# A change to a kernel

A Trainium2 kernel in raw Bass. Each change is traced through the code before it is run; then its result is given, and at the end why.

## The inputs

From the reference program:

~~~python
kernel_name = 'mk_xattn_ffn_d1_seqx_r4_b34ea5'
~~~

The reference program's inputs, by name, type and shape:

~~~text
x: float32 [8, 256, 256]
ctx_1024: float32 [8, 77, 256]
L0_xattn_ln_gamma: float32 [256]
L0_xattn_ln_beta: float32 [256]
L0_xattn_w_q: float32 [256, 1024]
L0_xattn_w_kv: float32 [256, 2048]
L0_xattn_w_out: float32 [1024, 256]
L0_xattn_b_out: float32 [256]
L0_xattn_gate: float32 [1]
L0_ffn_w_gate: int32 [768, 256]
L0_ffn_w_up: int32 [768, 256]
L0_ffn_w_down: int32 [256, 768]
~~~

## The kernel

This version passes the check below. Parts that the changes do not touch are left out, as marked.

~~~python
from contextlib import ExitStack
import concourse.bass as bass
from concourse import mybir
F32 = mybir.dt.float32
F32R = mybir.dt.float32r
I32 = mybir.dt.int32
ACT = mybir.ActivationFunctionType
ALU = mybir.AluOpType
AXIS_X = mybir.AxisListType.X
P = 128
BANK = 512
HEADS = 16
EPS = 1e-5
RSQRT_SEED = 0x5F3759DF
HOISTED = 2
MISC_BANKS = (6, 7, 3)
SCORE_BANKS = (0, 1, 2)
LAST_BANKS = (1, 2, 4, 5, 0, 7)
LAST_X1T_BANKS = (0, 6)
LAST_DOWN_BANKS = (3, 6)
PE_ORDER = "T0 S2 T1 X1T S3 V0 XT G0 G1 G2 T2 G3 S0 T3 G4 G5 V1 S1 O0 O1 D0 D1".split()
# ... lines 22 to 40 stand in the diff
EXACT = 4096.0
QUANT = 1.0 / 127.0
def xattn_ffn_kernel(nc, x, ctx_in, ln_gamma, ln_beta, w_q, w_kv, w_out, b_out, gate,
                     w_gate, w_up, w_down, out):
    B, S, D = x.shape
    K = ctx_in.shape[1]
    INNER = w_q.shape[1]
    DH = INNER // HEADS
    HID = w_gate.shape[0]
    DC = D // P
    NT = S // P
    IC = INNER // P
    FC = HID // P
    HK = HEADS * K
    HG = HEADS // 2
    HB = HG // 2
    CR = B * K
    RC = (CR + P - 1) // P
    HALF = B // 2
    HC = HALF * K
    SCALE = DH ** -0.5
    NU = 2 * NT
    GK = HG * K
    BK = HB * K
    Q = NT * P
    WP = 4
    WK_AT = (0, 1, 2, 4, 6, IC)
    VS = 4
    LN_STEPS = 2 + 9
# ... lines 70 to 75 left out
    whole, weights_in, parts_in, before_loop = ExitStack(), ExitStack(), ExitStack(), ExitStack()
    with whole:
        def sem(name):
            return whole.enter_context(nc.semaphore(name))
        def sb(name, shape, dt=F32, where=whole):
            return where.enter_context(nc.sbuf_tensor(name, shape, dt))
# ... lines 82 to 109 left out
        wg = sb("wg", [P, DC, HID], F32R)
        wu = sb("wu", [P, DC, HID], F32R)
        wd = sb("wd", [P, FC, D], F32R)
        with parts_in:
            ctx_raw = sb("ctx_raw", [P, RC, D], where=parts_in)
            wk_raw = sb("wk_raw", [P, DC, INNER], where=parts_in)
            wk_hi = sb("wk_hi", [P, DC, INNER], F32R, where=parts_in)
            wk_lo = sb("wk_lo", [P, DC, INNER], F32R, where=parts_in)
            wq_raw = sb("wq_raw", [P, DC, INNER], where=parts_in)
        t_all = sb("t_all", [P, DC, B, HK])
        with before_loop:
# ... lines 121 to 127 left out
            ct_hi = sb("ct_hi", [P, DC, CR], F32R, where=before_loop)
            ct_lo = sb("ct_lo", [P, DC, CR], F32R, where=before_loop)
# ... lines 130 to 146 left out
            wd_t = sb("wd_t", [P, FC, D], where=raw_read)
        h_hi = sb("h_hi", [P, FC, Q], F32R)
        h_lo = sb("h_lo", [P, FC, Q], F32R)
# ... lines 150 to 164 left out
        ps = whole.enter_context(nc.psum_tensor("ps", [P, 8, BANK], F32))
        ps_p = ps[:, 4:6, :]
        s_in = {n: sem(f"in_{n}") for n in "wq wv wo wg wu wd small".split()}
# ... lines 168 to 170 left out
        s_vrow = [sem(f"v_rows_{r}_stored") for r in range(RC)]
        s_ident0, s_ident = sem("ident_zeroed"), sem("ident_ready")
        s_job = sem("job_done")
        s_act, s_dve = sem("job_copied_by_act"), sem("job_copied_by_dve")
        s_wkh, s_wkl = sem("wk_hi_ready"), sem("wk_lo_ready")
        s_wvh, s_wvl = sem("wv_hi_ready"), sem("wv_lo_ready")
        s_woh, s_wol = sem("wo_hi_ready"), sem("wo_lo_ready")
        s_float = [sem(f"{n}_made_float") for n in ("wg", "wu", "wd")]
        s_large = [sem(f"largest_of_{n}") for n in ("wg", "wu", "wd")]
        s_row, s_rows = sem("largest_of_a_partition"), sem("largest_of_partitions_transposed")
        s_flag = sem("inexact_flag_step")
        s_wf = [sem(f"{n}_in_place") for n in ("wg", "wu", "wd")]
# ... lines 183 to 186 left out
        xt_done, x2t_done, gu_done = sem("xt_done"), sem("x2t_done"), sem("gu_done")
        down_done, proj_done = sem("down_done"), sem("proj_done")
        max_done, sub_done, sum_done, rec_done = sem("max_done"), sem("sub_done"), sem("sum_done"), sem("rec_done")
        olo_done, x2lo_done, gated, hid_done = sem("olo_done"), sem("x2lo_done"), sem("gated"), sem("hid_done")
# ... lines 191 to 193 left out
        xhat_done, y_done = sem("xhat_done"), sem("y_done")
        exp_done, pt_copied, ohi_done = sem("exp_done"), sem("pt_copied"), sem("ohi_done")
        thi_done, tanh_done, hhi_done = sem("thi_done"), sem("tanh_done"), sem("hhi_done")
        x2hi_done, xn_done, xnhi_done = sem("x2hi_done"), sem("xn_done"), sem("xnhi_done")
        probs_done, tlo_done, hlo_done = sem("probs_done"), sem("tlo_done"), sem("hlo_done")
        xres_biased, xnlo_done = sem("xres_biased"), sem("xnlo_done")
        shared = [n for n in PE_ORDER if n in ("X1T", "XT", "G0", "G1", "G2", "G3", "G4", "G5", "D0", "D1", "O0", "O1")]
        bank = {n: MISC_BANKS[i % len(MISC_BANKS)] for i, n in enumerate(shared)}
        def last_user(b, name):
            at = shared.index(name) - len(MISC_BANKS)
# ... lines 204 to 229 left out
        first_v = len(jobs)
        jobs += [("v", r, n) for r in range(RC) for n in range(2)]
        last_v = len(jobs) - 1
# ... lines 233 to 237 left out
        def banks_of(n):
# ... lines 239 to 241 left out
            if j[0] == "k":
                at = 2 * ((j[1] + 1) % 3)
# ... lines 244 to 246 left out
            if j[0] == "t":
                at = 2 * ((n - first_t) % 4)
                return [at, at + 1]
            if j[0] == "v":
                at = V_BANKS[n - first_v]
# ... lines 252 to 262 left out
        by_act = {n: i + 1 for i, n in enumerate(act_jobs)}
        by_dve = {n: i + 1 for i, n in enumerate(dve_jobs)}
        holder, before = {}, []
# ... lines 266 to 268 left out
        def evacuated(eng, n):
            if n in by_act:
                eng.wait_ge(s_act, by_act[n])
            if n in by_dve:
                eng.wait_ge(s_dve, by_dve[n])
# ... lines 274 to 277 left out
        def score_bank(b, u, r):
            return SCORE_BANKS[(2 * NU * b + 2 * u + r) % len(SCORE_BANKS)]
        def last(b):
            return isinstance(b, int) and b == B
        def hid_of(b, f):
            return t_all[:, 0, f, 0:Q] if last(b) else hid[:, f % 2, :]
        def tanh_of(b, f):
            return t_all[:, 1, f, 0:Q] if last(b) else tanh_g[:, f % 2, :]
        def gate_up_psum(b, f):
# ... lines 287 to 294 stand in the diff
            return ps[:, LAST_X1T_BANKS[t], 0:DC * P].rearrange("p (c q) -> p c q", c=DC)
        def rows(r):
            return min(P, CR - r * P)
        def psum_of(n):
            j, b = jobs[n], banks_of(n)[0]
            if j[0] == "ctx":
                return ps[:, b, 0:DC * P].rearrange("p (c r) -> p c r", c=DC)[:, :, 0:rows(j[1])]
            if j[0] == "v":
                return ps[0:rows(j[1]), b, :]
            if j[0] == "k":
                return ps[:, b:b + 2, 0:HC]
            if j[0] == "t":
                return ps[:, b:b + 2, 0:HC].rearrange("p e (b k) -> p e b k", k=K)
            return ps[:, b, :].rearrange("p (c r) -> p c r", c=2)
# ... lines 309 to 322 left out
        def parts(n):
            j = jobs[n]
            if j[0] == "ctx":
                cols = slice(j[1] * P, j[1] * P + rows(j[1]))
# ... lines 327 to 359 left out
        def body(order, stages, b, now=True, ffn=True, nxt=True, later=()):
# ... lines 361 to 376 left out
        def other_rounds(order, stages, later=()):
# ... lines 378 to 382 left out
        def _(sp):
            def weights_in_place(i):
                if i == 1:
                    sp.wait_ge(s_wol, 1)
                if i == 2:
                    sp.wait_ge(s_ln, 2 * X_STEPS)
                for f in range(FC // 2):
                    evacuated(sp, first_f + i * FC // 2 + f)
                sp.dma_start((wg, wu, wd)[i][:].bitcast(F32), (wg_t, wu_t, wd_t)[i][:]).then_inc(s_wf[i], 16)
            def load_res(b):
                if isinstance(b, int) and b == 0:
                    sp.wait_ge(s_job, last_v + 1)
                if isinstance(b, int) and b == 1:
                    sp.wait_ge(s_wf[0], 16)
# ... lines 397 to 399 left out
            def load_ln(n):
                if n < B:
                    sp.wait_ge(xhat_done, NT * n)
                    sp.dma_start(x_ln[:], x_dram[:, n]).then_inc(xln_in, 16)
            def store(b):
                if last(b):
                    for t in range(NT):
                        sp.wait_ge(y_done, NT * (b - 1) + t + 1)
                        sp.dma_start(out_dram[:, b - 1, t], residual_of(b, 1)[:, t]).then_inc(y_out, 16)
                    return
                sp.wait_ge(y_done, NT * b)
                sp.dma_start(out_dram[:, b - 1], residual_of(b, 1)).then_inc(y_out, 16)
            def load_v(n):
                if isinstance(n, int) and n == 1:
                    weights_in_place(0)
                    weights_in_place(1)
                    for s in s_vrow:
# ... lines 417 to 424 stand in the diff
            for i in range(WP):
                cols = slice(i * INNER // WP, (i + 1) * INNER // WP)
                sp.dma_start(wk_raw[:, :, cols], w_kv_rows[:, :, cols]).then_inc(s_wk[i], 16)
                if i == 0:
                    sp.dma_start(ctx_raw[:, CTX_FIRST:RC - 1, :], whole_rows[:, CTX_FIRST:RC - 1, :]).then_inc(s_ctx[1], 16)
                    sp.dma_start(ctx_raw[0:rows(RC - 1), RC - 1, :], ctx_rows[(RC - 1) * P:CR, :]).then_inc(s_ctx[1], 16)
# ... lines 431 to 437 left out
            for name, raw, w in (("wg", wg_raw, w_gate), ("wu", wu_raw, w_up), ("wd", wd_raw, w_down)):
# ... lines 439 to 445 left out
            sp.dma_start(bias[:], b_out.rearrange("(a n) -> a n", a=1).to_broadcast([P, D])).then_inc(s_in["small"], 16)
# ... lines 447 to 451 left out
            load_ln(1)
            for r in range(RC):
                for n in range(2):
                    evacuated(sp, first_v + 2 * r + n)
                sp.dma_start(v_scratch[r * P:r * P + rows(r), :],
                             v_out[0:rows(r), v_slot(r), :]).then_inc(s_vrow[r], 16)
# ... lines 458 to 464 stand in the diff
            body(SP_ORDER, stages, B, now=False, nxt=False)
            sp.wait_ge(y_out, 16 * (B - 1 + NT))
        @block.tensor
        def _(pe):
            mm = nc.tensor.matmul
            def job(n):
                j = jobs[n]
                kind = j[0]
                for m in before[n]:
                    evacuated(pe, m)
# ... lines 475 to 477 left out
                o = psum_of(n)
                if kind == "ctx":
                    m = rows(j[1])
                    if j[1] in (0, CTX_FIRST):
                        pe.wait_ge(*((s_ctx[0], 16) if j[1] == 0 else (s_ctx[1], 32)))
                    for c in range(DC):
# ... lines 484 to 500 stand in the diff
                    for a in range(2):
                        i = 2 * j[1] + a
                        for c in range(DC):
                            ins = nc.tensor.transpose(o[:, a, c * P:(c + 1) * P],
                                                      wq_raw[:, c, i * P:(i + 1) * P], ident[:])
                if kind == "t":
                    i, half, c = j[1:]
                    if half == 0 and c == 0:
                        evacuated(pe, jobs.index(("k", i)))
                        evacuated(pe, jobs.index(("wq", i // 2)))
                    cols = slice(half * HC, (half + 1) * HC)
                    ws = slice(c * P, (c + 1) * P)
                    terms = ((wqt_hi, kt_hi), (wqt_lo, kt_hi), (wqt_hi, kt_lo))
                    for at, (w, k) in enumerate(terms):
                        for e in range(2):
                            ds = slice(e * DH, (e + 1) * DH)
                            ins = mm(ps[:, banks_of(n)[e], 0:HC], w[ds, i, ws], k[ds, i, cols],
                                     start=at == 0, stop=at == len(terms) - 1)
                if kind == "v":
                    if n == first_v:
                        pe.wait_ge(s_wvl, 1)
                    cols = slice(j[2] * BANK, (j[2] + 1) * BANK)
                    rs = slice(j[1] * P, j[1] * P + rows(j[1]))
                    for c in range(DC):
                        mm(o, ct_hi[:, c, rs], wv_hi[:, c, cols], start=c == 0, stop=False)
                        mm(o, ct_hi[:, c, rs], wv_lo[:, c, cols], start=False, stop=False)
                        ins = mm(o, ct_lo[:, c, rs], wv_hi[:, c, cols], start=False, stop=c == DC - 1)
                if kind in ("wg", "wu", "wd"):
# ... lines 529 to 533 left out
                    for a in range(2):
                        for c in range(2):
                            if kind == "wd":
                                f = 2 * j[1] + a
                                ins = nc.tensor.transpose(o[:, a, c * P:(c + 1) * P],
                                                          wd_raw[:, c, f * P:(f + 1) * P], ident[:])
                            else:
                                raw = wg_raw if kind == "wg" else wu_raw
                                ins = nc.tensor.transpose(o[:, c, a * P:(a + 1) * P],
                                                          raw[:, 2 * j[1] + a, c * P:(c + 1) * P], ident[:])
                ins.then_inc(s_job, 1)
# ... lines 545 to 547 left out
            def transpose_largest():
                pe.wait_ge(s_row, 1)
                pe.wait_ge(xn_done, DC)
                nc.tensor.transpose(ps[0:1, bank["XT"], 0:P], largest_row[:], ident[:]).then_inc(s_rows, 1)
            pe.wait_ge(s_ident, 1)
            warm_up(7, WARM_UP[0])
            for n in range(first_v):
                job(n)
                if n == RC - 1:
                    warm_up(7, WARM_UP[1])
            def claim(b, name):
                if isinstance(b, int) and b < 0:
                    return
                user = last_user(b, name)
                if user:
                    pe.wait_ge(*user)
            def scores(b, u):
                g, t = divmod(u, NT)
                if u == 0:
                    pe.wait_ge(xnhi_done, b + 1)
# ... lines 568 to 576 stand in the diff
                    wait(pe, sub_done, 2 * NU * b + 2 * u + r + 1 - len(SCORE_BANKS))
                    cols = slice((g * HG + r * HB) * K, (g * HG + (r + 1) * HB) * K)
                    for c in range(DC):
                        mm(o, xn_hi[:, c, qs], t_hi[:, c, cols], start=c == 0, stop=False)
                    if t == 0 and r == 0:
                        pe.wait_ge(tlo_done, 2 * b + g + 1)
                    for c in range(DC):
                        mm(o, xn_hi[:, c, qs], t_lo[:, c, cols], start=False, stop=False)
                    if u == 0 and r == 0:
                        pe.wait_ge(xnlo_done, b + 1)
                    for c in range(DC):
                        ins = mm(o, xn_lo[:, c, qs], t_hi[:, c, cols], start=False, stop=c == DC - 1)
                    ins.then_inc(scores_done, 1)
            def transpose_probs(b, g, t):
# ... lines 591 to 598 stand in the diff
                        wait(pe, olo_done, NU * b + 2 * g + m - 1)
                    else:
                        pe.wait_ge(pt_copied, 8 * b + 4 * g + m - 1)
                    for h in range(HB):
                        hh = q * HB + h
                        ins = nc.tensor.transpose(ps_p[0:K, m % 2, h * P:(h + 1) * P],
                                                  probs[:, u, hh * K:(hh + 1) * K], ident[:])
                    ins.then_inc(pt_done, 1)
            def values(b, g):
# ... lines 608 to 610 left out
                for i in range(2):
                    for pair in range(2):
                        for e in range(2):
                            h = 4 * i + 2 * pair + e
                            gh = g * HG + h
                            ins = mm(ps_p[e * DH:(e + 1) * DH, i, pair * Q:(pair + 1) * Q],
                                     v[:, gh * DH:(gh + 1) * DH], pt[:, h, :], start=True, stop=True)
                    ins.then_inc(pv_done, 1)
            def transpose_x(n):
# ... lines 620 to 625 left out
                for c in range(DC):
                    for t in range(NT):
                        ins = nc.tensor.transpose(ps[:, bank["XT"], c * Q + t * P:c * Q + (t + 1) * P],
                                                  x_hat[:, t, c * P:(c + 1) * P], ident[:])
                ins.then_inc(xt_done, 1)
            def transpose_x1(b):
                pe.wait_ge(x1hat_done, NT * b)
                for c in range(DC):
                    for t in range(NT):
                        ins = nc.tensor.transpose(ps[:, bank["X1T"], c * Q + t * P:c * Q + (t + 1) * P],
                                                  x1_hat[:, t, c * P:(c + 1) * P], ident[:])
                ins.then_inc(x2t_done, 1)
            def transpose_x1_tile(t):
# ... lines 639 to 641 left out
                for c in range(DC):
                    ins = nc.tensor.transpose(x1t_psum(t)[:, c, :], x1_hat[:, t, c * P:(c + 1) * P], ident[:])
                ins.then_inc(x2t_done, 1)
            def whole(ap, general):
                return ap.bitcast(F32) if general else ap
            def gate_up(b, f, general):
                if f == 0:
                    pe.wait_ge(s_wf[0], 16)
                    pe.wait_ge(s_wf[1], 16)
                    pe.wait_ge(x2hi_done, b)
                claim(b, f"G{f}")
                fs = slice(f * P, (f + 1) * P)
                o = gate_up_psum(b, f)
                for w, at in ((wg, 0), (wu, Q)):
                    for x2 in (x2_hi, x2_lo):
                        if f == 0 and at == 0 and x2 is x2_lo:
                            pe.wait_ge(x2lo_done, b)
                        for c in range(DC):
# ... lines 660 to 692 stand in the diff
                claim(b, f"D{t}")
                o = ps[:, bank[f"D{t}"], 0:D]
                ts = slice(t * P, (t + 1) * P)
                for f in range(FC):
                    if t == 0:
                        pe.wait_ge(hhi_done, FC * (b - 1) + f + 1)
                    mm(o, whole(h_hi[:, f, ts], general), whole(wd[:, f, :], general), start=f == 0, stop=False)
                    if t == 0:
                        pe.wait_ge(hlo_done, FC * (b - 1) + f + 1)
                    ins = mm(o, whole(h_lo[:, f, ts], general), whole(wd[:, f, :], general), start=False, stop=f == FC - 1)
                ins.then_inc(down_done, 1)
            def project(b, t):
                if isinstance(b, int) and b == 0 and t == 0:
                    pe.wait_ge(s_wol, 1)
                claim(b, f"O{t}")
                o = ps[:, bank[f"O{t}"], 0:D]
                ts = slice(t * P, (t + 1) * P)
                for i in range(IC):
                    if t == 0 and i % 2 == 0:
                        pe.wait_ge(ohi_done, NU * b + i // 2 + 1)
                    mm(o, o_hi[:, i, ts], wo_hi[:, i, :], start=i == 0, stop=False)
                    mm(o, o_hi[:, i, ts], wo_lo[:, i, :], start=False, stop=False)
                    if t == 0 and i % 2 == 0:
                        pe.wait_ge(olo_done, NU * b + i // 2 + 1)
                    ins = mm(o, o_lo[:, i, ts], wo_hi[:, i, :], start=False, stop=i == IC - 1)
                ins.then_inc(proj_done, 1)
            def stages_of(general):
                stages = {"X1T": ("ffn", transpose_x1), "XT": ("next", transpose_x)}
                for u in range(NU):
                    stages[f"S{u}"] = ("next" if u < HOISTED else "now", scores, u)
                    stages[f"T{u}"] = ("now", transpose_probs, u // NT, u % NT)
                for t in range(NT):
                    stages[f"V{t}"] = ("now", values, t)
                    stages[f"D{t}"] = ("ffn", down, t, general)
                    stages[f"O{t}"] = ("now", project, t)
                for f in range(FC):
                    stages[f"G{f}"] = ("ffn", gate_up, f, general)
# ... lines 730 to 738 stand in the diff
            pe.wait_ge(s_flag, 2)
            inexact_here = pe.value_load(inexact[0:1, 0:1])
            with pe.If(inexact_here > 0):
                first_round(PE_ORDER, stages_of(True))
                other_rounds(PE_ORDER, stages_of(True), PE_END)
                finish(PE_END, stages_of(True))
            with pe.Else():
                first_round(PE_ORDER, stages_of(False))
                other_rounds(PE_ORDER, stages_of(False), PE_END)
                finish(PE_END, stages_of(False))
        @block.scalar
        def _(act):
            def copy(n):
                act.wait_ge(s_job, n + 1)
                if n < first_t:
                    for part in parts(n):
                        ins = nc.scalar.copy(part[1], part[0])
                    ins.then_inc(s_act, 1)
                else:
                    if jobs[n][0] == "v" and jobs[n][1] == VS:
                        act.wait_ge(s_vrow[v_slot(VS)], 16)
                    nc.scalar.copy(target(n), psum_of(n)).then_inc(s_act, 1)
            def wk_part(i):
                cols = slice(WK_AT[i] * P, WK_AT[i + 1] * P)
                act.wait_ge(s_wk[WK_AT[i] * WP // IC], 16)
                nc.scalar.copy(wk_hi[:, :, cols], wk_raw[:, :, cols]).then_inc(s_wkh, 1)
            def wout_hi():
                act.wait_ge(s_in["wo"], 16)
                act.wait_ge(s_job, last_v + 1)
                nc.scalar.copy(wo_hi[:], wo_raw[:]).then_inc(s_woh, 1)
# ... lines 769 to 777 left out
            def tanh_of_gate():
                act.wait_ge(s_in["small"], 64)
                nc.scalar.activation(tgate[:], tgate[:], ACT.Tanh).then_inc(s_tgate, 1)
            def exponentials(b, u):
                act.wait_ge(sub_done, 2 * (NU * b + u + 1))
                nc.scalar.activation(probs[:, u, :], probs[:, u, :], ACT.Exp, scale=SCALE).then_inc(exp_done, 1)
# ... lines 784 to 807 left out
            def split_t(n, g):
                if isinstance(n, int) and n == 0:
                    act.wait_ge(s_job, last_t + 1)
                    act.wait_ge(s_dve, max(by_dve[m] for m in by_dve if m <= last_t))
                    act.wait_ge(s_act, max(by_act[m] for m in by_act if m <= last_t))
# ... lines 813 to 817 left out
            def affine_x(n):
                act.wait_ge(xt_done, n + 1)
                if isinstance(n, int) and n == 0:
                    act.wait_ge(s_in["small"], 64)
                if not (isinstance(n, int) and n == 0):
                    act.wait_ge(xnhi_done, n)
                    act.wait_ge(xnlo_done, n)
                for c in range(DC):
                    nc.scalar.activation(xn[:, c, :], ps[:, bank["XT"], c * Q:(c + 1) * Q], ACT.Identity,
                                         scale=gamma[:, c:c + 1], bias=beta[:, c:c + 1]).then_inc(xn_done, 1)
                act.wait_ge(xn_done, DC * (n + 1))
                if not (isinstance(n, int) and n == 0):
                    act.wait_ge(scores_done, 2 * NU * n)
                nc.scalar.copy(xn_hi[:], xn[:]).then_inc(xnhi_done, 1)
            def split_x2(b):
                act.wait_ge(x2t_done, b)
                nc.scalar.copy(x2_hi[:], ps[:, bank["X1T"], :].rearrange("p (c q) -> p c q", c=DC)).then_inc(x2hi_done, 1)
# ... lines 835 to 850 stand in the diff
            def split_h(b, f):
                act.wait_ge(hid_done, FC * (b - 1) + f + 1)
                nc.scalar.copy(h_hi[:, f, :], hid_of(b, f)).then_inc(hhi_done, 1)
            stages = {"X1": ("ffn", split_x2), "X": ("next", affine_x),
                      "Ta": ("next", split_t, 0), "Tb": ("next", split_t, 1)}
            for u in range(NU):
                stages[f"E{u}"] = ("next" if u < HOISTED else "now", exponentials, u)
                stages[f"C{u}"] = ("now", copy_pt, u // NT, u % NT)
            for g in range(2):
                stages[f"O{g}"] = ("now", copy_o, g)
            for f in range(FC):
                stages[f"t{f}"] = ("ffn", tanh, f)
# ... lines 863 to 871 stand in the diff
            other_rounds(ACT_ORDER, stages, ACT_END)
            finish(ACT_END, stages)
        @block.gpsimd
        def _(pool):
            nc.gpsimd.memset(ident[:], 0.0).then_inc(s_ident0, 1)
            pool.wait_ge(s_ident0, 1)
# ... lines 878 to 881 left out
            for i in range(len(WK_AT) - 1):
                cols = slice(WK_AT[i] * P, WK_AT[i + 1] * P)
                pool.wait_ge(s_wkh, i + 1)
                nc.gpsimd.tensor_tensor(wk_lo[:, :, cols], wk_raw[:, :, cols], wk_hi[:, :, cols].bitcast(F32),
                                        ALU.subtract).then_inc(s_wkl, 1)
# ... lines 887 to 889 left out
            nc.gpsimd.tensor_tensor(wv_lo, wv_raw[:], wv_hi.bitcast(F32), ALU.subtract).then_inc(s_wvl, 1)
            steps = [0]
            def step(ins):
                steps[0] += 1
                ins.then_inc(s_ln, 1)
                if steps[0] % X_STEPS > 0:
                    pool.wait_ge(s_ln, steps[0])
            def x_scales(first, end):
                pool.wait_ge(consts_set, 3)
                pool.wait_ge(s_aggr, NT * end)
                at = slice(NT * first, NT * end)
# ... lines 901 to 908 left out
            def wout_lo():
                pool.wait_ge(s_woh, 1)
                nc.gpsimd.tensor_tensor(wo_lo[:], wo_raw[:], wo_hi[:].bitcast(F32), ALU.subtract).then_inc(s_wol, 1)
            def normalise(b, u):
                pool.wait_ge(rec_done, NU * b + u + 1)
                p = probs[:, u, :].rearrange("p (h k) -> p h k", k=K)
                nc.gpsimd.tensor_tensor(p, p, total[:, u, :].unsqueeze(2).to_broadcast([P, HG, K]),
                                        ALU.mult).then_inc(probs_done, 1)
            def split_t(n, g):
                pool.wait_ge(thi_done, 2 * n + g + 1)
                cols = slice(g * GK, (g + 1) * GK)
                nc.gpsimd.tensor_tensor(t_lo[:, :, cols], t_all[:, :, n, cols], t_hi[:, :, cols].bitcast(F32),
                                        ALU.subtract).then_inc(tlo_done, 1)
            def split_xn(n):
                pool.wait_ge(xnhi_done, n + 1)
                nc.gpsimd.tensor_tensor(xn_lo[:], xn[:], xn_hi[:].bitcast(F32), ALU.subtract).then_inc(xnlo_done, 1)
            def split_h(b, f):
# ... lines 926 to 935 stand in the diff
                pool.wait_ge(xres_in, 16 * (b + 1))
                nc.gpsimd.tensor_tensor(residual_of(b), residual_of(b), bias[:].unsqueeze(1).to_broadcast([P, NT, D]),
                                        ALU.add).then_inc(xres_biased, 1)
            stages = {"Ta": ("next", split_t, 0), "Tb": ("next", split_t, 1), "B": ("now", bias_x),
                      "X": ("next", split_xn)}
            for u in range(NU):
# ... lines 942 to 949 stand in the diff
                stages[f"F{i}"] = ("start", to_float, i)
            start(POOL_START, stages)
            first_round(POOL_ORDER, stages)
            other_rounds(POOL_ORDER, stages, POOL_END)
            finish(POOL_END, stages)
        @block.vector
        def _(dve):
            def copy(n):
                dve.wait_ge(s_job, n + 1)
                if n < first_t:
                    dve.wait_ge(s_act, by_act[n])
                    for psum, hi, lo in parts(n):
                        ins = nc.vector.tensor_tensor(lo, psum, hi.bitcast(F32), ALU.subtract)
                    ins.then_inc(s_dve, 1)
                else:
                    nc.vector.tensor_copy(target(n), psum_of(n)).then_inc(s_dve, 1)
# ... lines 966 to 979 left out
            def gated_bias():
                dve.wait_ge(s_tgate, 1)
                nc.vector.tensor_scalar(bias[:], bias[:], tgate[:, 0:1], None, ALU.mult).then_inc(s_bias, 1)
# ... lines 983 to 991 left out
            def exactness():
                dve.wait_ge(s_rows, 1)
                nc.vector.reduce_max(largest_of_all[:], ps[0:1, bank["XT"], 0:P], AXIS_X).then_inc(s_flag, 1)
# ... lines 995 to 1002 left out
            def maxima(b, u):
                half = 2 * (NU * b + u)
                psum = [ps[:, score_bank(b, u, r), 0:BK].rearrange("p (h k) -> p h k", k=K) for r in range(2)]
                heads = [slice(r * HB, (r + 1) * HB) for r in range(2)]
                for r in range(2):
# ... lines 1008 to 1010 left out
                    nc.vector.reduce_max(top[:, u, heads[r]], psum[r], AXIS_X).then_inc(max_done, 1)
                if b > 0:
                    dve.wait_ge(pt_done, 8 * (b - 1) + 2 * (u + 1))
                for r in range(2):
                    dve.wait_ge(max_done, half + r + 1)
                    nc.vector.tensor_tensor(
                        probs[:, u, r * BK:(r + 1) * BK].rearrange("p (h k) -> p h k", k=K), psum[r],
                        top[:, u, heads[r]].unsqueeze(2).to_broadcast([P, HB, K]),
                        ALU.subtract).then_inc(sub_done, 1)
# ... lines 1020 to 1027 left out
            def split_o(b, g):
                for i in range(2):
# ... lines 1030 to 1033 left out
                    nc.vector.tensor_tensor(o_lo[:, 2 * n:2 * n + 2, :],
                                            ps_p[:, i, :].rearrange("p (i q) -> p i q", i=2),
                                            o_hi[:, 2 * n:2 * n + 2, :].bitcast(F32), ALU.subtract).then_inc(olo_done, 1)
            def split_x2(b):
                dve.wait_ge(x2hi_done, b)
                nc.vector.tensor_tensor(x2_lo[:], ps[:, bank["X1T"], :].rearrange("p (c q) -> p c q", c=DC),
                                        x2_hi[:].bitcast(F32), ALU.subtract).then_inc(x2lo_done, 1)
# ... lines 1041 to 1047 stand in the diff
                dve.wait_ge(gated, n + 1)
                nc.vector.tensor_tensor(hid_of(b, f), hid_of(b, f), gate_up_psum(b, f)[:, Q:2 * Q],
                                        ALU.mult).then_inc(hid_done, 1)
            def normalise_x(n):
                if n in (0, FIRST_X):
                    dve.wait_ge(s_ln, X_STEPS if n == 0 else 2 * X_STEPS)
                dve.wait_ge(xln_in, 16 * (n + 1))
                if not (isinstance(n, int) and n == 0):
                    dve.wait_ge(xt_done, n)
                for t in range(NT):
                    col = NT * n + t
                    at = slice(col, col + 1) if isinstance(n, int) else bass.ds(col, 1)
                    nc.vector.tensor_scalar(x_hat[:, t, :], x_ln[:, t, :], mean1[:, at], rstd1[:, at],
                                            ALU.subtract, ALU.mult).then_inc(xhat_done, 1)
            def result(b, t):
                dve.wait_ge(down_done, NT * (b - 1) + t + 1)
                x1 = residual_of(b, 1)[:, t, :]
                nc.vector.scalar_tensor_tensor(x1, down_psum(b, t), 0.5 * QUANT ** 3, x1, ALU.mult, ALU.add).then_inc(y_done, 1)
            def residual(b, t):
# ... lines 1067 to 1070 left out
                nc.vector.scalar_tensor_tensor(x1, ps[:, bank[f"O{t}"], 0:D], tgate[:, 0:1], x1,
                                               ALU.mult, ALU.add).then_inc(x1_done, 1)
# ... lines 1073 to 1082 left out
            def norm_scale(b):
                dve.wait_ge(aggr_done, NT * (b + 1))
                done = [LN_STEPS * b]
                def step(ins):
                    done[0] += 1
                    ins.then_inc(ln_step, 1)
                    if done[0] < LN_STEPS * (b + 1):
                        dve.wait_ge(ln_step, done[0])
# ... lines 1091 to 1098 left out
            def normalise_x1(b):
                dve.wait_ge(ln_step, LN_STEPS * (b + 1))
                for t in range(NT):
                    nc.vector.tensor_scalar(x1_hat[:, t, :], residual_of(b)[:, t, :], mv[:, t, 0:1], rstd[:, t:t + 1],
                                            ALU.subtract, ALU.mult).then_inc(x1hat_done, 1)
            def scale_step_tile(t, i):
                col = slice(t, t + 1)
                done = LN_STEPS * (B - 1 + t)
# ... lines 1107 to 1110 left out
                if i == 1:
                    dve.wait_ge(aggr_done, NT * (B - 1) + t + 1)
                    nc.vector.tensor_scalar(var_eps[:, col], mv[:, col, 1], EPS, None, ALU.add).then_inc(ln_step, 1)
                    return
                dve.wait_ge(ln_step, done + i - 1)
                if i == 2:
                    nc.vector.tensor_scalar(rstd[:, col].bitcast(I32), var_eps[:, col].bitcast(I32), -0.5, RSQRT_SEED,
                                            ALU.mult, ALU.add).then_inc(ln_step, 1)
                elif i % 3 == 0:
                    nc.vector.tensor_tensor(tmp[:, col], rstd[:, col], rstd[:, col], ALU.mult).then_inc(ln_step, 1)
                elif i % 3 == 1:
                    nc.vector.scalar_tensor_tensor(tmp[:, col], tmp[:, col], -0.5, var_eps[:, col], ALU.mult,
                                                   ALU.mult).then_inc(ln_step, 1)
                else:
                    nc.vector.scalar_tensor_tensor(rstd[:, col], tmp[:, col], 1.5, rstd[:, col], ALU.add,
                                                   ALU.mult).then_inc(ln_step, 1)
            def normalise_x1_tile(t):
                dve.wait_ge(ln_step, LN_STEPS * (B + t))
                nc.vector.tensor_scalar(x1_hat[:, t, :], residual_of(B, 1)[:, t, :], mv[:, t, 0:1], rstd[:, t:t + 1],
                                        ALU.subtract, ALU.mult).then_inc(x1hat_done, 1)
            def split_x2_tile(t):
# ... lines 1132 to 1145 stand in the diff
                stages[f"M{u}"] = ("next" if u < HOISTED else "now", maxima, u)
                stages[f"Z{u}"] = ("next" if u < HOISTED else "now", sums, u)
            for t in range(NT):
                stages[f"O{t}"] = ("now", split_o, t)
                stages[f"Y{t}"] = ("ffn", result, t)
                stages[f"R{t}"] = ("now", residual, t)
            for f in range(FC):
                stages[f"H{f}"] = ("ffn", hidden, f)
            for t in range(NT):
                name = "ab"[t]
                stages["l" + name] = ("start", normalise_x1_tile, t)
                stages["x" + name] = ("start", split_x2_tile, t)
# ... lines 1158 to 1165 stand in the diff
            stages["job"] = copy
            for i in range(3):
                stages[f"B{i}"] = ("start", largest_weight, i)
            stages["BC"], stages["BR"] = ("start", largest_of_partition), ("start", exactness)
            stages["fill"] = lambda name: copy(copied_at[name]) if name in copied_at else None
            start(DVE_START, stages)
            first_round(DVE_ORDER, stages)
            other_rounds(DVE_ORDER, stages, DVE_END)
            finish(DVE_END, stages)
# ... lines 1175 to 1191 left out
~~~

## The check

Each version is built for the chip and then run in the instruction-level simulator with its race detector on. The run must end, and the outputs must be finite and agree with the reference within bounds. A version can fail by a data race, a semaphore race, a deadlock, NaN or inf, wrong values, a read of memory that it has not written, or a refusal by the build. The simulator fills memory that was never written with NaN and refuses most reads of bytes that still belong to an earlier tile. The race detector takes semaphore waits and drains, with what follows from them, as order. Queue order serves between TensorE's matmuls and transposes, except in the row-tile case below; on another engine it does not order a compute instruction's write after an earlier compute instruction's read, whatever the distance. It also counts as data races, when nothing orders them, two engines on one PSUM bank and 32-partition quadrant, reads included; two matmuls from different row tiles of one tiling mode into one bank and quadrant; and two Pool instructions in which different Q7 cores both read or both write the same 16 partitions, the cores being counted from each operand's start partition. A wait on an engine's compute instruction covers its earlier compute instructions. Most reads of SBUF or PSUM bytes last written under another tensor's name are refused, padding included.

## Change 1, to the kernel above

~~~diff
--- before.py
+++ after.py
@@ -22,19 +22,19 @@
 DVE_ORDER = "LN1 M2 LN Z2 X1 M3 O0 H0 Z3 H1 H2 M0 H3 H4 O1 Z0 H5 M1 R0 Z1 R1 AG Y0 Y1".split()
 ACT_ORDER = "Ta C0 C1 E2 X1 O0 X WO t0 t1 E3 t2 h0 C2 Tb t3 h1 C3 h2 t4 E0 h3 O1 h4 t5 h5 E1".split()
 POOL_ORDER = "P2 Ta X h0 P3 B WO h1 h2 h3 h4 Tb P0 h5 P1 XS2".split()
-SP_ORDER = "RES V LN OUT".split()
-PE_END = "O0.7 O1.7 xa D0.7 ga0 ga1 ga2 ga3 ga4 ga5 xb D1.7 gb0 gb1 gb2 gb3 gb4 gb5 da db".split()
-ACT_END = "xa ta0 ta1 ha0 ta2 ha1 ta3 ha2 ta4 ha3 ta5 xb ha4 tb0 ha5 tb1 hb0 tb2 hb1 tb3 hb2 tb4 hb3 tb5 hb4 hb5".split()
-DVE_END = ("R0.7 na0 na1 na2 na3 na4 na5 na6 na7 na8 na9 na10 na11 la R1.7 xa nb0 nb1 nb2 Y0.7 nb3 nb4 Ha0 nb5 nb6 Ha1 nb7 nb8 Ha2 "
-           "nb9 nb10 nb11 lb Ha3 Ha4 xb Ha5 Hb0 Y1.7 Hb1 Hb2 Hb3 Hb4 Hb5 ya yb").split()
-POOL_END = "ha0 ha1 ha2 ha3 ha4 ha5 hb0 hb1 hb2 hb3 hb4 hb5".split()
+SP_ORDER = "RES V LN WD OUT".split()
+PE_END = "O0.7 O1.7 xa D0.7 xb D1.7 g0 g1 g2 g3 g4 g5 d".split()
+ACT_END = "xa xb t0.8 t1.8 h0.8 t2.8 h1.8 t3.8 h2.8 t4.8 h3.8 t5.8 h4.8 h5.8".split()
+DVE_END = ("R0.7 na0 na1 na2 na3 na4 na5 na6 na7 na8 na9 na10 na11 la R1.7 nb0 nb1 nb2 xa nb3 nb4 nb5 nb6 nb7 nb8 nb9 nb10 nb11 lb "
+           "Y0.7 xb Y1.7 H0.8 H1.8 H2.8 H3.8 H4.8 H5.8 ya yb").split()
+POOL_END = "h0.8 h1.8 h2.8 h3.8 h4.8 h5.8".split()
 PE_START = "v0 XT v1 v2 v3 S0 v4 FL S1 v5 v6 v7 v8 v9".split()
 ACT_START = "Ta X v0 v1 v2 v3 Tb v4 E0 v5 TG E1 v6 v7 v8 v9".split()
 DVE_START = "LN B0 B1 B2 BC M0 BR s4 M1 Z0 Z1 s5 s6 s7 BI".split()
 POOL_START = "XS F0 F1 F2 Ta X Tb P0 P1".split()
 ACT_TS = "1 3 5 6 8 10 12 13 15".split()
 STATS_AFTER = "k2 w0 w1 k3 k4 w2 t2 t3".split()
-V_BANKS = (4, 5, None, 2, 3, 4, 5, None, 4, 5)
+V_BANKS = (4, 5, None, 2, 3, 4, 5, 4, 3, None)
 FIRST_X = 4
 CTX_FIRST = 3
 WARM_UP = (8, 2)
@@ -287,8 +287,6 @@
             return ps[:, LAST_BANKS[f], :] if last(b) else ps[:, bank[f"G{f}"], :]
         def tile(t):
             return slice(t * P, (t + 1) * P)
-        def count_in_tile(t, f):
-            return FC * (B - 1) + FC * t + f + 1
         def down_psum(b, t):
             return ps[:, LAST_DOWN_BANKS[t] if last(b) else bank[f"D{t}"], 0:D]
         def x1t_psum(t):
@@ -417,8 +415,6 @@
                         sp.wait_ge(s, 16)
                 wait(sp, pv_done, NU * n)
                 sp.dma_start(v[:], v_scratch.rearrange("(b k) n -> b k n", k=K)[n]).then_inc(v_in, 16)
-                if isinstance(n, int) and n == 1:
-                    weights_in_place(2)
             w_kv_rows = w_kv.rearrange("(c p) n -> p c n", p=P)
             whole_rows = ctx_rows[0:(RC - 1) * P, :].rearrange("(r p) d -> p r d", p=P)
             sp.dma_start(ctx_raw[:, 0:CTX_FIRST, :], whole_rows[:, 0:CTX_FIRST, :]).then_inc(s_ctx[0], 16)
@@ -458,7 +454,7 @@
                 if r == 1:
                     sp.wait_ge(s_vrow[0], 16)
                     load_v(0)
-            stages = {"RES": ("now", load_res), "LN": ("next", lambda n: load_ln(n + 1)),
+            stages = {"RES": ("now", load_res), "LN": ("next", lambda n: load_ln(n + 1)), "WD": ("first", weights_in_place, 2),
                       "OUT": ("ffn", store), "V": ("next", load_v)}
             first_round(SP_ORDER, stages)
             other_rounds(SP_ORDER, stages)
@@ -484,17 +480,33 @@
                         ins = nc.tensor.transpose(o[:, c, :], ctx_raw[0:m, j[1], c * P:(c + 1) * P], ident[0:m, 0:m])
                 if kind == "k":
                     i = j[1]
+                    ws = slice(i * P, (i + 1) * P)
+                    halves = [slice(n2 * HC, (n2 + 1) * HC) for n2 in range(2)]
+                    def whole_weight(n2):
+                        for c in range(DC):
+                            mm(o[:, n2, :], wk_hi[:, c, ws], ct_hi[:, c, halves[n2]], start=c == 0, stop=False)
+                    def context_remainder(n2):
+                        for c in range(DC):
+                            mm(o[:, n2, :], wk_hi[:, c, ws], ct_lo[:, c, halves[n2]], start=False, stop=False)
+                    def weight_remainder(n2):
+                        for c in range(DC):
+                            last_one = mm(o[:, n2, :], wk_lo[:, c, ws], ct_hi[:, c, halves[n2]], start=False, stop=c == DC - 1)
+                        return last_one
+                    if i == 0:
+                        pe.wait_ge(s_wkh, 1)
+                    if i in WK_AT and i > 0:
+                        pe.wait_ge(s_wkh, WK_AT.index(i) + 1)
+                    for n2 in range(2):
+                        if i == 0:
+                            pe.wait_ge(s_act, by_act[(HC - 1) // P if n2 == 0 else RC - 1])
+                        whole_weight(n2)
+                        if i == 0:
+                            evacuated(pe, (HC - 1) // P if n2 == 0 else RC - 1)
+                        context_remainder(n2)
                     if i in WK_AT:
                         pe.wait_ge(s_wkl, WK_AT.index(i) + 1)
-                    ws = slice(i * P, (i + 1) * P)
                     for n2 in range(2):
-                        cols = slice(n2 * HC, (n2 + 1) * HC)
-                        if i == 0:
-                            evacuated(pe, (HC - 1) // P if n2 == 0 else RC - 1)
-                        for c in range(DC):
-                            mm(o[:, n2, :], wk_hi[:, c, ws], ct_hi[:, c, cols], start=c == 0, stop=False)
-                            mm(o[:, n2, :], wk_hi[:, c, ws], ct_lo[:, c, cols], start=False, stop=False)
-                            ins = mm(o[:, n2, :], wk_lo[:, c, ws], ct_hi[:, c, cols], start=False, stop=c == DC - 1)
+                        ins = weight_remainder(n2)
                 if kind == "wq":
                     if j[1] == 0:
                         pe.wait_ge(s_in["wq"], 16)
@@ -568,9 +580,7 @@
                 if t == 0:
                     pe.wait_ge(thi_done, 2 * b + g + 1)
                 if isinstance(b, int) and b == 0 and u == 1:
-                    for n in range(first_v, last_v + 1):
-                        if V_BANKS[n - first_v] in (2, 3):
-                            evacuated(pe, n)
+                    evacuated(pe, first_v + V_BANKS.index(SCORE_BANKS[2]))
                 qs = slice(t * P, (t + 1) * P)
                 for r in range(2):
                     o = ps[:, score_bank(b, u, r), 0:BK]
@@ -591,8 +601,8 @@
                 u = NT * g + t
                 pe.wait_ge(probs_done, NU * b + u + 1)
                 if isinstance(b, int) and b == 0 and u == 0:
-                    for n in range(last_v - 2, last_v + 1):
-                        evacuated(pe, n)
+                    for at in (4, 5):
+                        evacuated(pe, last_v - V_BANKS[::-1].index(at))
                 for q in range(2):
                     m = 2 * t + q
                     if m < 2:
@@ -660,33 +670,31 @@
                             ins = mm(o[:, at:at + Q], whole(w[:, c, fs], general), whole(x2[:, c, :], general),
                                      start=x2 is x2_hi and c == 0, stop=x2 is x2_lo and c == DC - 1)
                 ins.then_inc(gu_done, 1)
-            def gate_up_tile(t, f, general):
+            def last_gate_up(f, general):
                 if f == 0:
-                    pe.wait_ge(x2hi_done, B + t)
-                if t == 1:
-                    pe.wait_ge(hid_done, count_in_tile(0, f))
-                elif LAST_BANKS[f] == bank["D0"]:
+                    pe.wait_ge(x2hi_done, B + NT - 1)
+                if LAST_BANKS[f] == bank["D0"]:
                     pe.wait_ge(y_done, NT * (B - 2) + 1)
                 fs = slice(f * P, (f + 1) * P)
                 o = gate_up_psum(B, f)
-                for w, at in ((wg, t * P), (wu, Q + t * P)):
+                for w, at in ((wg, 0), (wu, Q)):
                     for x2 in (x2_hi, x2_lo):
                         if f == 0 and w is wg and x2 is x2_lo:
-                            pe.wait_ge(x2lo_done, B + t)
+                            pe.wait_ge(x2lo_done, B + NT - 1)
                         for c in range(DC):
-                            ins = mm(o[:, at:at + P], whole(w[:, c, fs], general), whole(x2[:, c, tile(t)], general),
+                            ins = mm(o[:, at:at + Q], whole(w[:, c, fs], general), whole(x2[:, c, :], general),
                                      start=x2 is x2_hi and c == 0, stop=x2 is x2_lo and c == DC - 1)
                 ins.then_inc(gu_done, 1)
-            def down_tile(t, general):
-                if t == 0:
-                    pe.wait_ge(y_done, NT * (B - 1))
-                o = ps[:, LAST_DOWN_BANKS[t], 0:D]
+            def last_down(general):
+                pe.wait_ge(y_done, NT * (B - 1))
                 for f in range(FC):
-                    pe.wait_ge(hhi_done, count_in_tile(t, f))
-                    mm(o, whole(h_hi[:, f, tile(t)], general), whole(wd[:, f, :], general), start=f == 0, stop=False)
-                    pe.wait_ge(hlo_done, count_in_tile(t, f))
-                    ins = mm(o, whole(h_lo[:, f, tile(t)], general), whole(wd[:, f, :], general), start=False, stop=f == FC - 1)
-                ins.then_inc(down_done, 1)
+                    for done, h in ((hhi_done, h_hi), (hlo_done, h_lo)):
+                        pe.wait_ge(done, FC * (B - 1) + f + 1)
+                        for t in range(NT):
+                            ins = mm(ps[:, LAST_DOWN_BANKS[t], 0:D], whole(h[:, f, tile(t)], general), whole(wd[:, f, :], general),
+                                     start=f == 0 and h is h_hi, stop=f == FC - 1 and h is h_lo)
+                            if f == FC - 1 and h is h_lo:
+                                ins.then_inc(down_done, 1)
             def down(b, t, general):
                 if t == 0:
                     pe.wait_ge(s_wf[2], 16)
@@ -730,9 +738,9 @@
                 stages["job"], stages["fill"] = job, lambda name: job(stand_in[name])
                 for t in range(NT):
                     stages["x" + "ab"[t]] = ("start", transpose_x1_tile, t)
-                    stages["d" + "ab"[t]] = ("start", down_tile, t, general)
-                    for f in range(FC):
-                        stages["g" + "ab"[t] + str(f)] = ("start", gate_up_tile, t, f, general)
+                for f in range(FC):
+                    stages[f"g{f}"] = ("start", last_gate_up, f, general)
+                stages["d"] = ("start", last_down, general)
                 stages["FL"] = ("start", transpose_largest)
                 return stages
             start(PE_START, stages_of(False))
@@ -835,16 +843,9 @@
             def split_x2_tile(t):
                 act.wait_ge(x2t_done, B + t)
                 nc.scalar.copy(x2_hi[:, :, tile(t)], x1t_psum(t)).then_inc(x2hi_done, 1)
-            def tanh_tile(t, f):
-                act.wait_ge(gu_done, count_in_tile(t, f))
-                nc.scalar.activation(tanh_of(B, f)[:, tile(t)], gate_up_psum(B, f)[:, tile(t)], ACT.Tanh,
-                                     scale=QUANT / 2).then_inc(tanh_done, 1)
-            def split_h_tile(t, f):
-                act.wait_ge(hid_done, count_in_tile(t, f))
-                nc.scalar.copy(h_hi[:, f, tile(t)], hid_of(B, f)[:, tile(t)]).then_inc(hhi_done, 1)
             def tanh(b, f):
                 act.wait_ge(gu_done, FC * (b - 1) + f + 1)
-                if f >= 2:
+                if f >= 2 and not last(b):
                     act.wait_ge(gated, FC * (b - 1) + f - 1)
                 nc.scalar.activation(tanh_of(b, f), gate_up_psum(b, f)[:, 0:Q], ACT.Tanh,
                                      scale=QUANT / 2).then_inc(tanh_done, 1)
@@ -863,9 +864,6 @@
                 stages[f"h{f}"] = ("ffn", split_h, f)
             for t in range(NT):
                 stages["x" + "ab"[t]] = ("start", split_x2_tile, t)
-                for f in range(FC):
-                    stages["t" + "ab"[t] + str(f)] = ("start", tanh_tile, t, f)
-                    stages["h" + "ab"[t] + str(f)] = ("start", split_h_tile, t, f)
             stages["job"], stages["WO"], stages["TG"] = copy, ("first", wout_hi), ("start", tanh_of_gate)
             start(ACT_START, stages)
             first_round(ACT_ORDER, stages)
@@ -926,10 +924,6 @@
                 pool.wait_ge(hhi_done, FC * (b - 1) + f + 1)
                 nc.gpsimd.tensor_tensor(h_lo[:, f, :], hid_of(b, f), h_hi[:, f, :].bitcast(F32),
                                         ALU.subtract).then_inc(hlo_done, 1)
-            def split_h_tile(t, f):
-                pool.wait_ge(hhi_done, count_in_tile(t, f))
-                nc.gpsimd.tensor_tensor(h_lo[:, f, tile(t)], hid_of(B, f)[:, tile(t)], h_hi[:, f, tile(t)].bitcast(F32),
-                                        ALU.subtract).then_inc(hlo_done, 1)
             def bias_x(b):
                 if isinstance(b, int) and b == 0:
                     pool.wait_ge(s_bias, 1)
@@ -942,8 +936,6 @@
                 stages[f"P{u}"] = ("next" if u < HOISTED else "now", normalise, u)
             for f in range(FC):
                 stages[f"h{f}"] = ("ffn", split_h, f)
-                for t in range(NT):
-                    stages["h" + "ab"[t] + str(f)] = ("start", split_h_tile, t, f)
             stages["XS"], stages["XS2"] = ("start", x_scales, 0, FIRST_X), ("first", x_scales, FIRST_X, B)
             stages["WO"] = ("first", wout_lo)
             for i in range(3):
@@ -1041,7 +1033,7 @@
             def hidden(b, f):
                 n = FC * (b - 1) + f
                 dve.wait_ge(tanh_done, n + 1)
-                if f >= 2:
+                if f >= 2 and not last(b):
                     dve.wait_ge(hlo_done, n - 1)
                 nc.vector.scalar_tensor_tensor(hid_of(b, f), tanh_of(b, f), 1.0,
                                                gate_up_psum(b, f)[:, 0:Q], ALU.add, ALU.mult).then_inc(gated, 1)
@@ -1132,14 +1124,6 @@
                 dve.wait_ge(x2hi_done, B + t)
                 nc.vector.tensor_tensor(x2_lo[:, :, tile(t)], x1t_psum(t), x2_hi[:, :, tile(t)].bitcast(F32),
                                         ALU.subtract).then_inc(x2lo_done, 1)
-            def hidden_tile(t, f):
-                n = count_in_tile(t, f)
-                h, psum = hid_of(B, f)[:, tile(t)], gate_up_psum(B, f)
-                dve.wait_ge(tanh_done, n)
-                nc.vector.scalar_tensor_tensor(h, tanh_of(B, f)[:, tile(t)], 1.0, psum[:, tile(t)], ALU.add,
-                                               ALU.mult).then_inc(gated, 1)
-                dve.wait_ge(gated, n)
-                nc.vector.tensor_tensor(h, h, psum[:, Q + t * P:Q + (t + 1) * P], ALU.mult).then_inc(hid_done, 1)
             stages = {"X1": ("ffn", split_x2), "LN": ("next", normalise_x), "AG": ("now", aggregate),
                       "LN1": ("ffn", lambda b: normalise_x1(b - 1))}
             for u in range(NU):
@@ -1158,8 +1142,6 @@
                 stages["y" + name] = ("start", result, B, t)
                 for i in range(LN_STEPS + 1):
                     stages[f"n{name}{i}"] = ("start", scale_step_tile, t, i)
-                for f in range(FC):
-                    stages[f"H{name}{f}"] = ("start", hidden_tile, t, f)
             for b in range(FIRST_X, B):
                 stages[f"s{b}"] = ("start", stats_of, b)
             stages["BI"] = ("start", gated_bias)
~~~

### Trace

1. Hunks in order.
- Tables: SP_ORDER gains WD. The four END lists go from per-tile to whole-width tokens. V_BANKS changes for v7, v8 and v9.
- `count_in_tile` is removed.
- SP `load_v` loses `weights_in_place(2)`, and a "first" stage WD calls it instead.
- PE "k" job: three passes with waits on s_wkh, s_act and s_wkl.
- `scores`: at b=0, u=1 it waits for one v job instead of two.
- `transpose_probs`: it waits for the last v jobs in banks 4 and 5 instead of v7 to v9.
- `last_gate_up` and `last_down` replace the tile forms (banks 1,2,4,5,0,7 and 3,6).
- ACT, Pool and DVE: tile forms are dropped, and `not last(b)` skips waits in tanh and hidden.

2. V_BANKS. v0..v9 = 4,5,None,2,3,4,5,4,3,None. Within the jobs, `for m in before[n]: evacuated(pe, m)` guards reuse: v5 waits v0, v6 waits v1, v7 waits v5, v8 waits v4, v9 waits v2. The text that builds holder/before is left out, but `holder, before = {}, []` and this loop show its role. Can v7 wait for something ACT reaches too late? ACT_START is `E0 v5 TG E1 v6 v7`. v5 needs E0, hence S0, issued before v5 on PE. E1 needs S1, also before v5. No cycle.

3. S1 at b=0: score_bank(0,1,0)=2 and score_bank(0,1,1)=0. `V_BANKS.index(SCORE_BANKS[2])` = index(2) = 3, so v3 is awaited. Bank 3 holds no scores, so dropping v4 costs nothing. Bank 0 is guarded by sub_done >= 1. S0 uses banks 0 and 1, after thi_done, which follows all t copies.

4. T0 at b=0 writes ps_p, banks 4 and 5. The reversed tuple is None,3,4,5,...: index(4)=2 gives v7, index(5)=3 gives v6. Both are the true last users. v8 (bank 3) and v9 (None) are now unawaited here. Who writes those banks next?

5. The shared list is X1T XT G0..G5 O0 O1 D0 D1 over (6,7,3): X1T=6, XT=7, G0=3, G1=6, G2=7, G3=3, G4=6, G5=7, O0=3, O1=6, D0=7, D1=3. In round 0 the nine ffn places X1T, G0..G5, D0, D1 appear to take the nine transposition jobs (3 × FC/2, with FC=6) through `stand_in`. Being jobs, they wait by before[]: the bank-3 one on v8, the bank-6 one on v9. O0 and O1 come after them.

6. The bank for None is left out (lines 252 on). Could it be 7, so that round 0's XT overwrites v9? FL writes bank["XT"]=7 after v4, waiting only on s_row and xn_done. With v2 in bank 7 it could overwrite v2 before its copy, a fault the passing version would already have. Bank 6 is the reading consistent with the printed code, and step 5 then covers v9.

7. Other uses of the lost T0 wait: pt is written by ACT in `copy_pt`, whose lines are left out. The residual load waits `s_job, last_v + 1`. load_v(0) reads batch 0's scratch rows after s_vrow[0], unchanged. load_v(1) waits every s_vrow. Nothing printed loses its order.

8. WD. "first" is already used as `("first", x_scales, FIRST_X, B)`, so `("first", weights_in_place, 2)` has the same call form. How the final `body(SP_ORDER, stages, B, ...)` skips it is left out. Round 0 on SP: RES, V (load_v(1), weights 0 and 1), LN, WD. LN waits xhat_done 2·NT, set by normalise_x(1), whose load was issued earlier. WD waits s_ln 2·X_STEPS (Pool's XS2 in round 0) and the wd copies (through D1 of round 0). None of those needs a later SP action. D0 of round 1 waits s_wf[2] >= 16. Does load_ln(2), now earlier, lose protection? x_ln is guarded by xhat_done, and normalise_x(4) waits s_ln itself. Whether wd_t shares bytes with h_hi cannot be seen. No printed writer ever got its order from the wd DMA being issued before load_ln(2), since issue order gives no completion.

9. k job, i=0: s_wkh >= 1 covers columns 0:P. With HC-1 over P naming the last ctx job of the first half, by_act of that job covers ct_hi, as ACT writes hi (`nc.scalar.copy(part[1], part[0])`). The second half waits for job RC-1. `evacuated` then adds DVE's ct_lo before context_remainder. i=1 waits s_wkh 2, i=2 waits 3, i=3 rides on it, i=4 waits 4, i=6 waits 5; s_wkl follows likewise. Are two open groups a problem? o[:,0] and o[:,1] are banks b and b+1, so one start flag clears nothing of the other (the Trainium skill's PSUM page: the zero region is one bank). Stop comes at the last weight remainder, and ins is the very last matmul. Correct sums.

10. Tail, x2. x2hi_done and x2lo_done reach B-1 after round 7's ffn, then B and B+1 for the two tiles. g0 waits B+NT-1 = B+1 on both, so both tiles of x2 are ready and banks 0 and 6 of the transposes have been read. That frees bank 0 for g4 and bank 6 for the down product.

11. Tail banks: 1, 2, 0 were scores; T stages waited probs_done, which follows exp and sub. 4 and 5: project waited olo_done through the fourth. 7: D0.7, read by Y0.7; g5 tests `LAST_BANKS[f] == bank["D0"]` and waits y_done 2·(B-2)+1, exactly Y0.7. Bank 3: last_down waits y_done NT·(B-1), Y1.7 included. Both halves of a gate/up bank run as sequential groups; clearing bits on the second start keeps the first's finished data.

12. END order as a cycle hunt: la → PE xa → ACT xa → DVE xa; DVE goes on to lb, then Y0.7 needs D0.7, which follows xa on PE and needs no lb. DVE xb needs PE xb after D0.7, ACT xb. Y1.7 needs D1.7, whose bank 3 claim is on R0.7. Then H0.8 needs t0.8, g0. ACT's t1.8, ahead of h0.8, needs g1 only. Closed without a cycle.

13. Skipped waits for last(b): tanh_of and hid_of give a separate t_all[:,1,f] and t_all[:,0,f] for each f in 0..5, so no slot is reused. Earlier readers of t_all are ordered by PE's tlo_done waits before gu_done. Counts: gu_done, tanh_done, hid_done at 6(B-1)+f+1, one increment per f, all matching.

14. h_hi rewrite by h0.8: hid_done ← tanh ← gu_done of g0, after D1.7 on PE, so the old reads are over. Pool's h_lo write follows hhi_done.

15. last_down: f=0 with h_hi starts banks 3 and 6; f=5 with h_lo stops both and increments once per t, t=0 first. ya waits NT(B-1)+1 and reads bank 3 while PE writes bank 6: different banks. No remaining use of count_in_tile is printed.

16. Weighing: no printed line yields a fault. The riskiest new access is the early reuse of v8's and v9's banks after T0, closed by `for m in before[n]: evacuated(pe, m)` in the stand-in jobs. The unseen None bank and the "first" handling leave some doubt. The forecast is that the check will be passed.

Verdict before the run: it passes the check (chance of passing: 83 in 100).

### Result

The version failed with a data race.

~~~text
RaceCondition: Single-core race (core 0)
WRITE(h_lo) without proper synchronization with prior op READ(wd_t) that updates wd_in_place to 16, but this WRITE only waited on wd_in_place >= 0. The prior op is SDMA packets on HWDGE queue of SP (qSPDynamicHW) engines 0,1,2,3,4,5,6,7,8,9,10,11,12,13,14,15 (#37 on engine 0).
Prior Instruction I-124 :  SP DMACopy wait:S[job_copied_by_dve]>=40 out=[dt.float32@wd_set:[[1536, 128], [1, 1536]]] in=[dt.float32@wd_t_set:[[1536, 128], [1, 1536]]] queue=qSPDynamicHW mode=Copy oob_is_err=True cce_op=AluOpType.bypass single_packet=False ant_dge_precooked=False  update:S[wd_in_place]+=16
Current Instruction I-6283 :  PL TensorTensor wait:S[hhi_done]>=1 out=[dt.float32r@h_lo_set:[[1536, 128], [1, 256]]] in=[dt.float32@hid_set:[[512, 128], [1, 256]], dt.float32@h_hi_set:[[1536, 128], [1, 256]]] op=AluOpType.subtract  update:S[hlo_done]++1
~~~

## Trying a fix

I-124 is the wd copy of `weights_in_place(2)`, which reads `wd_t`; I-6283 is Pool's `split_h` for b=1, f=0 (`hhi_done` >= 1), writing `h_lo` over those bytes. Before the change, wd was issued ahead of `load_ln(2)`. Within one ring a later write follows an earlier read, so `xln_in`, awaited by `normalise_x(2)`, ordered DVE's H0 and then `h_lo`. `SP_ORDER` now puts LN before WD and breaks that chain; step 8 wrongly denied it. `down` waits for `s_wf[2]` too late. A repair must order the first FFN writes after the DMA's completion. In `gate_up`, beside the waits for `s_wf[0]` and `s_wf[1]`, one wait covers tanh, hid, `h_hi` and `h_lo`, and LN stays early.

~~~diff
--- before.py
+++ after.py
@@ -659,4 +659,5 @@
                     pe.wait_ge(s_wf[0], 16)
                     pe.wait_ge(s_wf[1], 16)
+                    pe.wait_ge(s_wf[2], 16)
                     pe.wait_ge(x2hi_done, b)
                 claim(b, f"G{f}")
~~~

`h_lo` follows `hhi_done`, `hid_done`, `tanh_done` and `gu_done`, hence the new wait and the finished read. WD needs XS2 and the wd copies, all from round 0, so round 1's G0 closes no cycle. `x2_lo` is written before G0 and stays outside the wait; the run passed it without a report, so it likely shares no bytes with `wd_t`. The main risk is a later fault in the rewritten tail that this race hid. Chance of passing: 85 in 100.

The patched version passed the check.

The pass confirms that the wait cures the fault on the simulated run; the patched version was not run on a chip. It orders more than needed: G0 and the tanh work wait for wd, though only the reuse of `wd_t` needed it. "must" is too strong, since WD before LN would also serve. Overlap with `h_hi` stays unproven, and that `x2_lo` shares no bytes remains a guess. That the `wd` copies all belong to round 0 rests on left-out lines; the run shows only that no cycle closed.

## Why change 1 failed

The Trainium skill's DMA page decides the case: on one queue of one SDMA engine, a later completion shows that earlier descriptors have finished reading, not writing. The message puts the wd copy on engines 0 to 15; that the x load of `load_ln(2)` uses all of those rings too is inferred from its 128 partitions. Round 1's `RES` load cannot replace that x load: `bias_x` runs after `h0`, and `R0` after `H0`.

A chip could be harmed too: a late DMA would copy `h_lo` values into `wd`. How often is not known from these runs.

The trace in hindsight. Step 8 went wrong. It says "No printed writer ever got its order from the wd DMA being issued before load_ln(2), since issue order gives no completion." That treats finished reading like finished writing. Within one queue of one DMA engine a later write does come after an earlier read, and the hazard was exactly such a read.

The step also left the byte sharing as unseeable. Yet `where=raw_read` on `wd_t`, with `h_hi` and `h_lo` allocated just outside that scope, was printed and called for a wait to be named. Following `h_lo` back from Pool's `split_h` gives `hhi_done`, `hid_done`, `gu_done` and `s_wf[0]`, `s_wf[1]`, but not `s_wf[2]`, which the patched version adds in `gate_up`.

Step 14 checked `h_hi` and `h_lo` only for the last round and missed their first writes at b = 1. Step 16 was then wrong to say that no printed line yields a fault and to name the reuse of v8's and v9's banks as the riskiest access.

To carry over. When a DMA moves later on its queue, find which later DMA's completion used to show that its source had been read, and check that the first writer reusing those source bytes still waits on something that covers it.
